# A change to a kernel

A Trainium2 kernel in raw Bass. Each change is traced through the code before it is run; then its result is given, and at the end why.

## The kernel

This version passes the check below. Parts that the changes do not touch are left out, as marked.

~~~python
from contextlib import ExitStack
import concourse.bass as bass
from concourse import mybir
ALU = mybir.AluOpType
ACT = mybir.ActivationFunctionType
AX = mybir.AxisListType
F32 = mybir.dt.float32
BF16 = mybir.dt.bfloat16
P = 128
HEADS = 16
LN_EPS = 1e-5
INT8_MAX = 127.0
TINY = 1e-12
NEG = -1.0e30
ROUND = 1.5 * 2.0 ** 23
HG = 4
CH = 512
TPC = CH // P
# ... lines 19 to 24 left out
MAX_BUFS = 4
def at_least(eng, sem, value):
    if not isinstance(value, int) or value > 0:
        eng.wait_ge(sem, value)
# ... lines 29 to 42 left out
def build(nc, x, wq, wk, wv, wo, ffn, out):
    B, T, D = x.shape
    DH = D // HEADS
    SCALE = float(DH) ** -0.5
    GROUPS = B * HEADS // HG
    CHUNKS = T // CH
    TILES = T // P
    HALVES = D // P
    GR = HG * DH
# ... lines 52 to 55 left out
    STEPS = [(c, kb) for c in range(CHUNKS) for kb in range(TPC * (c + 1))]
    NS = len(STEPS)
    FIRST = [STEPS.index((c, 0)) for c in range(CHUNKS)]
    LAST = [FIRST[c] + TPC * (c + 1) - 1 for c in range(CHUNKS)]
    PIECES = [(j, i, b, min(CH, P * (i + 1) - CH * b))
              for j in range(HG) for i in range(TILES) for b in range(i // TPC + 1)]
    NP = len(PIECES)
    PER_HEAD = NP // HG
    assert NP % MAX_BUFS == 0
    skip = lambda c, kb: P * max(0, kb - TPC * c)
    MAX_TURN_AT = NS - 5
    cols = lambda steps: sum(HG * (CH - skip(*STEPS[k])) for k in steps)
    AHEAD = 0
    while sum(w for *_, w in PIECES[:AHEAD + 1]) <= cols(range(MAX_TURN_AT, NS)):
        AHEAD += 1
    STREAM = [(1, n) for n in range(AHEAD, NP)] + [(2, n) for n in range(AHEAD)]
    QUOTA, n, seen = [], 0, 0
    for k, (c, kb) in enumerate(STEPS):
        QUOTA.append([])
        for j in range(HG):
            done = cols(range(k)) + (j + 1) * (CH - skip(c, kb))
            while n < NP and seen + PIECES[STREAM[n][1]][3] <= done + CH:
# ... lines 78 to 80 left out
    assert n == NP and QUOTA[MAX_TURN_AT][-1] >= NP - AHEAD
    XCHUNKS = B * CHUNKS
    UNITS_X, QK_UNITS = 6, 4
    PIECES_0 = sorted(PIECES, key=lambda p: p[1] // TPC)
    HEAD_DONE_0 = [max(n for n, p in enumerate(PIECES_0) if p[0] == j) + 1 for j in range(HG)]
    FRONT_QUOTA, n, seen = [], 0, 0
    total = sum(w for *_, w in PIECES)
    for m in range(XCHUNKS):
        FRONT_QUOTA.append([])
        for u in range(UNITS_X):
            share = max(0, UNITS_X * m + u + 1 - MIX_FROM) / (UNITS_X * XCHUNKS - MIX_FROM)
            while n < NP and seen < total * share:
                seen += PIECES_0[n][3]
                n += 1
            FRONT_QUOTA[m].append(n)
    assert FRONT_QUOTA[-1][-1] == NP
    LAG = 2
    ENDS = B * CHUNKS
    HALF = CH // 2
# ... lines 100 to 110 stand in the diff
    def score_slot(n):
        return n % 3
    UNITS = NS * HG + 1
    TURN_POS = (MAX_TURN_AT + 1) * HG
    def unit_pos(k, j, pieces=True):
        n = k * HG + j
        return n + 1 if n >= TURN_POS and pieces else n
# ... lines 118 to 122 left out
    def max_use(g, n):
        return NP * g + n
    qparts = nc.dram_tensor("qparts", [PARTS, B * D, T], BF16).ap()
    kparts = nc.dram_tensor("kparts", [PARTS, B * D, T], BF16).ap()
    heads_out = nc.dram_tensor("heads_out", [B * D, T], F32).ap()
    row_sums = nc.dram_tensor("row_sums", [CHUNKS, B * HEADS, CH], F32).ap()
    row_inv = nc.dram_tensor("row_inv", [CHUNKS, B * HEADS, CH], F32).ap()
    with ExitStack() as ctx:
        sb = lambda name, shape, dt: ctx.enter_context(nc.sbuf_tensor(name, shape, dt))
        sem = lambda name: ctx.enter_context(nc.semaphore(name))
        ps_max = ctx.enter_context(nc.psum_tensor("ps_max", [P, MAX_BUFS, CH], F32))
        ps_score = ctx.enter_context(nc.psum_tensor("ps_score", [P, 3, CH], F32))
# ... lines 135 to 139 left out
        wT = sb("wT", [P, 4, HALVES, D], F32)
        ffn_q = sb("ffn_q", [P, HALVES, D], BF16)
        ffn_scale = sb("ffn_scale", [P, D], F32)
        V = sb("V", [P, GROUPS, TILES, GR], F32)
        ready = sem("consts_ready")
        pe_mark, dve_mark, pool_mark = sem("pe_mark"), sem("dve_mark"), sem("pool_mark")
        with ExitStack() as c2:
            sb2 = lambda name, shape, dt: c2.enter_context(nc.sbuf_tensor(name, shape, dt))
            sem2 = lambda name: c2.enter_context(nc.semaphore(name))
            QM_words = sb2("QM", [P, HG * T // 2], F32)
            QM = QM_words[:, :].bitcast(BF16).rearrange("p (j t) -> p j t", j=HG)
            KM = sb2("KM", [P, HG, CHUNKS // 2, CH], BF16)
            QS = sb2("QS", [KROWS, CHUNKS, HG, CH], BF16)
            KS = sb2("KS", [KROWS, CHUNKS, HG, CH], BF16)
# ... lines 154 to 162 left out
            accS = sb2("accS", [P, 2, CH], F32)
            EYE = 2 * DH
            V_words = V[:, :, :, :].rearrange("p g t r -> p (g t r)")
            third = sb2("end_slots", [P, 6 * TPC * D], F32)
            W = TPC * D
            w_nat = PR_words[:, 0:5 * HALVES * D].rearrange("p (n h m) -> p n h m", n=5, h=HALVES)
            x_at = 5 * HALVES * D
# ... lines 170 to 173 left out
            ffnT = sb2("ffnT", [P, HALVES, D], F32)
            ffnT_q = sb2("ffnT_q", [P, HALVES, D], BF16)
            amax = sb2("amax", [P, HALVES], F32)
            fscale = sb2("fscale", [P, HALVES], F32)
            finv = sb2("finv", [P, HALVES], F32)
            fdiag = sb2("fdiag", [P, HALVES, P], F32)
# ... lines 180 to 201 left out
            slot = lambda m, n, shape, dt, off=0: words(pieces_of_room[m % SLOTS * 3 + n][0],
                                                        pieces_of_room[m % SLOTS * 3 + n][1] + off, shape, dt)
            o_in = lambda m: slot(m, 0, (HALVES, CH), F32)
            inv_in = lambda m: slot(m, 1, (HALVES, CH), F32)
            work = lambda m: slot(m, 2, (TPC, D), F32)
# ... lines 207 to 214 stand in the diff
            var_eps = sb2("var_eps", [P, SLOTS, 2, TPC], F32)
            rstd = sb2("rstd", [P, SLOTS, 2, TPC], F32)
            minus_half = sb2("minus_half", [P, TPH], F32)
            amax3 = sb2("amax3", [P, SLOTS, TPC], F32)
# ... lines 219 to 226 stand in the diff
            e_res = sem2("residual_added")
            e_stat = [sem2(f"stats_done{n}") for n in range(2)]
            e_mom = [sem2(f"moments_done{n}") for n in range(2)]
            e_rstd = [sem2(f"rstd_steps{n}") for n in range(2)]
            e_norm = [sem2(f"normed{n}") for n in range(2)]
# ... lines 232 to 239 left out
            QSTEPS = 3 + TPH + 1
            s_am = [sem2(f"max_operands_in{j}") for j in range(HG)]
# ... lines 242 to 248 left out
            s_reduced = sem2("max_buffer_read")
# ... lines 250 to 253 left out
            s_accS = sem2("acc_copied")
            s_masked = sem2("diagonals_masked")
            s_ost = [sem2(f"heads_stored{n}") for n in range(2)]
# ... lines 257 to 260 left out
            OST = 16 * (HG + 1)
            SPLIT = 4
# ... lines 263 to 269 left out
            with nc.Block() as block:
                @block.sync
                def _(sp):
                    def load_max_operands(g, j):
                        for h in range(2):
                            for t, (a, b) in enumerate(MAX_TERMS):
                                r = MAX_HALF * h + DH * t
                                rows = bass.ds(g * GR + j * DH, DH)
                                sp.dma_start(QM[r:r + DH, j, :], qparts[a, rows, :]).then_inc(s_am[j], 16)
# ... lines 279 to 281 left out
                    def load_stack(g, c, stack, src, terms, done):
                        for t, a in enumerate(terms):
                            sp.dma_start(stack[DH * t:DH * t + DH, c, :, :],
                                         src[a, bass.ds(g * GR, GR), c * CH:c * CH + CH]
                                         .rearrange("(j d) n -> d j n", d=DH)).then_inc(done, 16)
# ... lines 287 to 291 left out
                    def store_heads(g, c):
                        sp.wait_ge(s_accS, CHUNKS * g + c + 1)
                        for j in range(HG):
                            sp.dma_start(heads_out[bass.ds(g * GR + j * DH, DH), c * CH:c * CH + CH],
                                         accS[EYE * j:EYE * j + DH, c % 2, :]).then_inc(s_ost[c % 2], 16)
                        sp.dma_start(row_sums[c, bass.ds(g * HG, HG), :],
                                     accS[DH:P:EYE, c % 2, :]).then_inc(s_ost[c % 2], 16)
                    def group(g, first=0, pieces=True, pieces2=True):
                        def q_stack(c):
                            if pieces:
                                sp.wait_ge(s_st, score_base(g) + unit_pos(LAST[c], HG - 1) + 1)
                                load_stack(g + 1, c, QS, qparts, Q_TERMS, s_qs[c])
                        def k_stack(c):
                            if pieces:
                                sp.wait_ge(s_st, score_base(g) + unit_pos(FIRST[-1] + TPC * (c + 1) - 1, HG - 1) + 1)
                                load_stack(g + 1, c, KS, kparts, K_TERMS, s_ks[c])
                        def max_in(j):
                            if pieces2:
                                sp.wait_ge(s_reduced, head_end(g + 1, j) + 1)
                                load_max_operands(g + 2, j)
                        def max_rows(c):
                            if pieces:
                                sp.wait_ge(s_ms, SPLIT * (g + 2))
                                sp.wait_ge(s_st, score_base(g) + unit_pos(LAST[c], HG - 1) + 1)
# ... lines 316 to 347 left out
                    def store_parts(n):
                        b, c = divmod(n, CHUNKS)
                        for u in range(QK_UNITS):
                            sp.wait_ge(part3, QK_UNITS * n + u + 1)
                            r0 = b * D + u % 2 * P
                            sp.dma_start((qparts, kparts)[u // 2][:, r0:r0 + P, c * CH:c * CH + CH].rearrange("a r t -> r a t"),
                                         parts[:, n % 2, u]).then_inc(stored[n % 2], 16)
                    def load_first_operands(c):
                        sp.wait_ge(stored[c % 2], 16 * QK_UNITS * (c // 2 + 1))
                        t0 = c * CH
                        for t, (a, b) in enumerate(MAX_TERMS):
                            for h in range(2):
                                r = MAX_HALF * h + DH * t
                                sp.dma_start(QM[r:r + DH, :, t0:t0 + CH],
                                             qparts[a, 0:GR, t0:t0 + CH].rearrange("(j d) n -> d j n", d=DH))\
                                    .then_inc(s_first[c], 16)
                            r = MAX_HALF * (c % 2) + DH * t
                            sp.dma_start(KM[r:r + DH, :, c // 2, :],
                                         kparts[b, 0:GR, t0:t0 + CH].rearrange("(j d) n -> d j n", d=DH))\
                                .then_inc(s_first[c], 16)
                    def next_max_in(j):
                        sp.wait_ge(s_reduced, HEAD_DONE_0[j])
                        load_max_operands(1, j)
                    load_x(0)
                    for n, w in enumerate((wq, wk, wv, wo, ffn)):
                        sp.dma_start(w_nat[:, n], w.rearrange("(h p) m -> p h m", p=P)).then_inc(w_in[n], 16)
# ... lines 374 to 383 left out
                        if n == XCHUNKS - 2:
                            next_max_in(0)
                            next_max_in(1)
                    sp.wait_ge(s_ms, SPLIT)
                    for c in range(CHUNKS):
# ... lines 389 to 394 stand in the diff
                    nth = lambda m: m // SLOTS + 1
                    def load(m):
                        b, t0 = place(m)
                        if m == 2:
                            sp.wait_ge(s_vg, CHUNKS * GROUPS)
                        if m >= SLOTS:
# ... lines 401 to 425 stand in the diff
                    for m in range(CHUNKS):
                        sums_in(m)
                    group(GROUPS - 2, pieces2=False)
                    def store_result(e):
                        m, s = divmod(e, 2)
                        b, t0 = place(m)
                        sp.wait_ge(e_norm[1], TPH * (e + 1))
                        sp.dma_start(out[b, t0 + s * HALF:t0 + s * HALF + HALF, :].rearrange("(t p) d -> p t d", p=P),
                                     half_of(work(m), s)).then_inc(e_out[m % SLOTS], 16)
                    store_heads(GROUPS - 2, CHUNKS - 1)
                    for k in range(DONE_AT + 1):
# ... lines 437 to 444 stand in the diff
                        for m in due(k, "sums_back", CHUNK_START):
                            if m >= CHUNKS:
                                sums_back(m)
                        for m in due(k, "load", CHUNK_START):
                            if m >= EARLY_LOADS:
                                load(m)
# ... lines 451 to 457 stand in the diff
                def _(pe):
                    def turn_x(n, h):
                        if h == 0:
                            pe.wait_ge(x_in[n % 2], 16 * (n // 2 + 1))
                            at_least(pe, x_copied_v, n)
# ... lines 463 to 467 left out
                    def unit(n, u):
# ... lines 469 to 471 left out
                        if u in (1, 2):
                            at_least(pe, v_copied, 2 * n - 2 + u)
                        else:
                            at_least(pe, rest1, QK_UNITS * n + max(0, u - 2))
                        bank = ps_score[:, u % 3, :]
                        if u < QK_UNITS:
                            w, nh = divmod(u, 2)
                            for mh in range(HALVES):
                                m = pe.matmul(bank, wT[:, w, mh, nh * P:nh * P + P], xT[:, n % 2, mh, :],
                                              start=mh == 0, stop=mh == HALVES - 1)
                            m.then_inc(proj, 1)
                        else:
                            for t in range(2):
                                tile = 2 * (u - QK_UNITS) + t
                                for mh in range(HALVES):
                                    m = pe.matmul(bank[:, t * D:t * D + D], xT[:, n % 2, mh, tile * P:tile * P + P],
                                                  wT[:, 2, mh, :], start=mh == 0, stop=mh == HALVES - 1)
                            m.then_inc(v_proj, 1)
                    def ffn_weights():
                        pe.wait_ge(f_step, 12)
                        for kh in range(HALVES):
                            for nh in range(HALVES):
                                m = pe.transpose(ps_max[:, 2, :].bitcast(BF16)[:, kh * D + nh * P:kh * D + nh * P + P],
                                                 ffnT_q[:, nh, kh * P:kh * P + P], ident_b[:, :])
                        m.then_inc(f_pe, 1)
                        for nh in range(HALVES):
                            m = pe.matmul(ps_max[:, 3, nh * P:nh * P + P], ones[:, :], fdiag[:, nh, :],
# ... lines 499 to 509 left out
                    def front():
# ... lines 511 to 523 left out
                        done = 0
                        for n in range(XCHUNKS):
                            if n == 1:
                                ffn_weights()
                            for u in range(UNITS_X):
# ... lines 529 to 533 left out
                                done = FRONT_QUOTA[n][u]
# ... lines 535 to 548 left out
                    def turn_maxima(use, pos, group_no):
                        pe.wait_ge(s_comb, HG * (group_no + 1))
# ... lines 551 to 553 left out
                        pe.transpose(ps_score[0:NM, score_slot(pos), 0:P], maxes[:, :, :, :].rearrange("p c j r -> p (c j r)"),
                                     ident[:, :]).then_inc(s_st, 1)
                    def values(g, k, pieces=True):
                        c, kb = STEPS[k]
                        s = skip(c, kb)
                        pe.wait_ge(s_exp, score_base(g) + unit_pos(k, HG - 1, pieces) + 1)
                        if kb == 0:
                            at_least(pe, s_accS, CHUNKS * g + c)
# ... lines 562 to 565 left out
                        for j in range(HG):
                            m = pe.matmul(ps_acc[EYE * j:EYE * j + EYE, s:CH], VG[:, kb, j, :], PR[:, k % 4, j, 0:CH - s],
                                          start=kb == 0, stop=k == LAST[c])
                        m.then_inc(s_pv, 1)
                    def group(g, first=0, pieces=True, pieces2=True):
                        n = 0
                        for k, (c, kb) in enumerate(STEPS):
# ... lines 573 to 577 left out
                            for j in range(HG):
                                pos = unit_pos(k, j, pieces)
                                at_least(pe, s_exp, score_base(g) + pos - behind(pos) + 1)
                                bank = ps_score[:, score_slot(pos), :]
                                pe.matmul(bank[:, 0:CH - s], KS[:, kb // TPC, j, kb % TPC * P:kb % TPC * P + P],
                                          QS[:, c, j, s:CH], start=True, stop=True).then_inc(s_st, 1)
                                while n < QUOTA[k][j]:
                                    on, m = STREAM[n]
# ... lines 586 to 591 stand in the diff
                                values(g, k - LAG, pieces)
                            elif not first:
                                values(g - 1, NS + k - LAG)
                            if k == MAX_TURN_AT and pieces:
                                turn_maxima(score_base(g) + TURN_POS, TURN_POS, g + 1)
                    def end_parts(k):
                        for e in due(k, "product"):
                            m, s = divmod(e, 2)
                            pe.wait_ge(e_take, e + 1)
                            at_least(pe, e_scaled, TPH * e)
                            for t in range(TPH):
                                for h in range(HALVES):
                                    at = s * HALF + t * P
                                    y = pe.matmul(ps_max[:, 3, t * D:t * D + D], hqT(m)[:, h, at:at + P],
                                                  ffn_q[:, h, :], start=h == 0, stop=h == HALVES - 1)
                            y.then_inc(e_prod, 1)
                        for e in due(k, "turn"):
                            m, s = divmod(e, 2)
                            pe.wait_ge(e_hq, e + 1)
                            at_least(pe, e_take, e)
                            for t in range(TPH):
                                for h in range(HALVES):
# ... lines 614 to 631 stand in the diff
                    pe.wait_ge(v_copied, 2 * XCHUNKS)
                    turn_maxima(0, TURN_POS, 0)
                    for n in range(AHEAD):
                        piece(1, n)
                    group(0, first=1)
                    with pe.Fori(1, GROUPS - 2) as g:
                        group(g)
                    group(GROUPS - 2, pieces2=False)
# ... lines 640 to 647 stand in the diff
                        act.wait_ge(x_turned, 2 * n + 1)
                        at_least(act, v_proj, 2 * (n - 1))
                        act.copy(xT[:, n % 2, 0, :], ps_acc[:, :]).then_inc(x_copied_a, 1)
                    def first_part(n, u):
                        q = QK_UNITS * n + u
                        act.wait_ge(proj, q + 1)
                        if u == 0:
                            at_least(act, stored[n % 2], 16 * QK_UNITS * (n // 2))
                        act.copy(parts[:, n % 2, u, 0, :], ps_score[:, u % 3, :]).then_inc(part1, 1)
# ... lines 657 to 660 left out
                    def copy_values(n, h):
                        b, c = divmod(n, CHUNKS)
                        act.wait_ge(v_proj, 2 * n + h + 1)
                        t0 = c * TPC + 2 * h
                        act.copy(V[:, b * (GROUPS // B):(b + 1) * (GROUPS // B), t0:t0 + 2, :],
                                 ps_score[:, (QK_UNITS + h) % 3, :].rearrange("p (t g r) -> p g t r", t=2, r=GR))\
# ... lines 667 to 679 left out
                    def take_maxima(use, pos, group_no):
                        act.wait_ge(s_st, use + 1)
                        at_least(act, s_ms, SPLIT * group_no)
                        act.mul(neg_max[:, :], ps_score[0:NM, score_slot(pos), 0:P], -1.0).then_inc(s_exp, 1)
                    def copy_acc(g, c):
                        act.wait_ge(s_pv, NS * g + LAST[c] + 1)
                        at_least(act, s_ost[c % 2], OST * (CHUNKS // 2 * g + c // 2))
                        act.copy(accS[:, c % 2, :], ps_acc[:, :]).then_inc(s_accS, 1)
                    def group(g, first=0, pieces=True):
                        for k, (c, kb) in enumerate(STEPS):
                            w = CH - skip(c, kb)
                            for j in range(HG):
                                pos = unit_pos(k, j, pieces)
                                act.wait_ge(s_st, score_base(g) + pos + 1)
                                if j == 0:
                                    at_least(act, s_pv, NS * g + k - 3)
                                act.activation(PR[:, k % 4, j, 0:w], ps_score[:, score_slot(pos), 0:w], ACT.Exp,
                                               scale=SCALE).then_inc(s_exp, 1)
                                if kb == 1 and j == HG - 1 and c >= first:
                                    copy_acc(g if c else g - 1, (c - 1) % CHUNKS)
                            if not pieces:
                                end_parts(k)
                            if k == MAX_TURN_AT and pieces:
                                take_maxima(score_base(g) + TURN_POS, TURN_POS, g + 1)
                    def end_parts(k):
                        for e in due(k, "take"):
                            m, s = divmod(e, 2)
                            act.wait_ge(e_turn, e + 1)
                            act.copy(hqT(m)[:, :, s * HALF:s * HALF + HALF],
                                     ps_max[:, 2, :].bitcast(BF16)[:, 0:HALVES * HALF].rearrange("p (h n) -> p h n", h=HALVES))\
                                .then_inc(e_take, 1)
# ... lines 711 to 717 stand in the diff
                    act.wait_ge(part3, QK_UNITS * XCHUNKS)
                    group(0, first=1)
                    with act.Fori(1, GROUPS - 1) as g:
                        group(g)
                    group(GROUPS - 1, pieces=False)
                    copy_acc(GROUPS - 1, CHUNKS - 1)
                    for k in range(NS, DONE_AT + 1):
                        end_parts(k)
                @block.vector
                def _(dve):
                    def reduce(n, j, i, b, w):
                        dve.tensor_reduce(block_max[:, j, i, b:b + 1], ps_max[:, n % MAX_BUFS, 0:w], AX.X, ALU.max)\
                            .then_inc(s_reduced, 1)
# ... lines 731 to 733 left out
                    def piece(g, n):
# ... lines 735 to 737 left out
                        if (n + 1) % PER_HEAD == 0:
                            if n + 1 == PER_HEAD and not (isinstance(g, int) and g == 0):
                                dve.wait_ge(s_exp, turn_use(g - 1) + 1)
                            dve.wait_ge(s_reduced, use + 1)
                            combine(PIECES[n][0])
                    def weights():
                        for n in range(5):
                            dve.wait_ge(w_turned, n + 1)
                            dst = wT[:, n] if n < 4 else ffnT[:, :]
                            dve.tensor_copy(dst, ps_max[:, n % 2, 0:CH].rearrange("p (h n) -> p h n", h=HALVES))\
# ... lines 748 to 754 left out
                        dve.tensor_scalar(fscale[:, :], amax[:, :], TINY, 1.0 / INT8_MAX, ALU.max, ALU.mult).then_inc(f_step, 1)
                        dve.wait_ge(f_step, 3)
                        dve.reciprocal(finv[:, :], fscale[:, :]).then_inc(f_step, 1)
# ... lines 758 to 769 left out
                        for h in range(HALVES):
                            dve.tensor_scalar(fdiag[:, h, :], ident[:, :], fscale[:, h:h + 1], None, ALU.mult)\
                                .then_inc(f_step, 1)
                    def copy_x(n):
                        dve.wait_ge(x_turned, 2 * n + 2)
                        at_least(dve, v_proj, 2 * (n - 1))
                        dve.tensor_copy(xT[:, n % 2, 1, :], ps_acc[:, :]).then_inc(x_copied_v, 1)
                    def take_rest(n, u):
                        q = QK_UNITS * n + u
                        dve.wait_ge(part1, q + 1)
                        at_least(dve, part3, q + 1 - RESTS)
                        dve.tensor_tensor(rest[:, q % RESTS, :], ps_score[:, u % 3, :], parts[:, n % 2, u, 0, :], ALU.subtract)\
                            .then_inc(rest1, 1)
                    def front():
                        weights()
                        done = 0
                        for n in range(XCHUNKS):
                            if n == 1:
                                dve.wait_ge(f_pe, 1)
                                dve.tensor_copy(ffn_q[:, :, :], ps_max[:, 2, :].bitcast(BF16)[:, 0:2 * D]
                                                .rearrange("p (h n) -> p h n", h=HALVES)).then_inc(f_copied, 1)
                                dve.wait_ge(f_pe, 2)
                                dve.tensor_copy(ffn_scale[:, :], ps_max[:, 3, 0:D]).then_inc(f_copied, 1)
                            for u in range(UNITS_X):
                                for m in range(done, FRONT_QUOTA[n][u]):
                                    dve.wait_ge(s_piece, m + 1)
                                    reduce(m, *PIECES_0[m])
                                done = FRONT_QUOTA[n][u]
# ... lines 798 to 801 left out
                        dve.wait_ge(s_reduced, NP)
                        for j in range(HG):
                            combine(j)
                    dve.memset(block_max[:, :, :, :], NEG).then_inc(s_low, 1)
                    dve.wait_ge(s_low, 1)
                    front()
                    for n in range(AHEAD):
                        piece(1, n)
# ... lines 810 to 818 stand in the diff
                                piece(g + on, n)
                            if not pieces2 and place == NP // 2:
                                for m in range(CHUNKS):
                                    invert_sums(m)
                    group(0)
                    with dve.Fori(1, GROUPS - 2) as g:
                        group(g)
                    group(GROUPS - 2, pieces2=False)
                    def moments_of(src, e, which):
                        z, t0 = e // 2 % SLOTS, e % 2 * TPH
                        for t in range(t0, t0 + TPH):
                            dve.bn_stats(stats[:, z, which, t, :], src[:, t, :]).then_inc(e_stat[which], 1)
                        dve.wait_ge(e_stat[which], TPH * (e + 1))
                        for t in range(t0, t0 + TPH):
                            dve.bn_aggr(moments[:, z, which, t, :], stats[:, z, which, t, :]).then_inc(e_mom[which], 1)
                    def norm(dst, src, e, which):
                        z, t0 = e // 2 % SLOTS, e % 2 * TPH
                        dve.wait_ge(e_rstd[which], 2 * (e + 1))
                        for t in range(t0, t0 + TPH):
                            dve.tensor_scalar(dst[:, t, :], src[:, t, :], moments[:, z, which, t, 0:1], rstd[:, z, which, t:t + 1],
                                              ALU.subtract, ALU.mult).then_inc(e_norm[which], 1)
                    def quantise(e):
                        m, s = divmod(e, 2)
                        z, t0, q0 = m % SLOTS, s * TPH, QSTEPS * e
                        rows = slice(t0, t0 + TPH)
                        dve.wait_ge(e_norm[0], TPH * (e + 1))
                        dve.tensor_reduce(amax3[:, z, rows], half_of(hid(m), s), AX.X, ALU.max, apply_absolute_value=True)\
                            .then_inc(e_q, 1)
                        dve.wait_ge(e_q, q0 + 1)
                        dve.tensor_scalar(lscale[:, z, rows], amax3[:, z, rows], TINY, 1.0 / INT8_MAX, ALU.max, ALU.mult)\
                            .then_inc(e_q, 1)
                        dve.wait_ge(e_q, q0 + 2)
                        dve.reciprocal(linv[:, z, rows], lscale[:, z, rows]).then_inc(e_q, 1)
                        dve.wait_ge(e_q, q0 + 3)
                        for t in range(t0, t0 + TPH):
                            dve.tensor_scalar(work(m)[:, t, :], hid(m)[:, t, :], linv[:, z, t:t + 1], INT8_MAX,
                                              ALU.mult, ALU.min).then_inc(e_q, 1)
# ... lines 856 to 865 stand in the diff
                            dve.wait_ge(e_res2, e + 1)
                            moments_of(hid(e // 2), e, 1)
                        for e in due(k, "scale"):
                            m, s = divmod(e, 2)
                            dve.wait_ge(e_prod, e + 1)
                            for t in range(TPH):
                                at = s * TPH + t
                                dve.scalar_tensor_tensor(out=work(m)[:, at, :], in0=ps_max[:, 3, t * D:t * D + D],
                                                         scalar=lscale[:, m % SLOTS, at:at + 1], in1=ffn_scale[:, :],
                                                         op0=ALU.mult, op1=ALU.mult).then_inc(e_scaled, 1)
                        for e in due(k, "norm1"):
                            norm(hid(e // 2), work(e // 2), e, 0)
# ... lines 878 to 884 stand in the diff
                                              half_of(work(m), s), ALU.add).then_inc(e_res, 1)
                            dve.wait_ge(e_res, e + 1)
                            moments_of(work(m), e, 0)
                @block.gpsimd
                def _(pool):
                    def constants():
# ... lines 891 to 894 left out
                        pool.affine_select(out=ident[:, :], in_=ident[:, :], compare_op=ALU.not_equal, fill=1.0,
                                           base=0, pattern=[[-1, P]], channel_multiplier=1).then_inc(made, 1)
                        pool.wait_ge(made, 4)
                        pool.tensor_copy(ident_b[:, :], ident[:, :]).then_inc(ready, 1)
                        pool.affine_select(out=mask_q[:, :], in_=mask_q[:, :], compare_op=ALU.is_ge, fill=NEG,
                                           base=0, pattern=[[-1, P]], channel_multiplier=1).then_inc(ready, 1)
# ... lines 901 to 905 left out
                    def values_in(g, r):
                        pool.tensor_copy(VG[:, TPC * r:TPC * r + TPC, :, 0:DH],
                                         V[:, bass.ds(g, 1), TPC * r:TPC * r + TPC, :]
                                         .rearrange("p g t (j d) -> p (g t) j d", d=DH)).then_inc(s_vg, 1)
                    def mask(g, k, pieces):
                        wait_apart(pool, s_exp, score_base(g) + unit_pos(k, HG - 1, pieces) + 1, pool_mark)
                        block = PR[:, k % 4, :, 0:P]
                        pool.affine_select(out=block, in_=block, compare_op=ALU.is_ge, fill=0.0, base=0,
                                           pattern=[[0, HG], [1, P]], channel_multiplier=-1).then_inc(s_masked, 1)
                    def split_maxima(group_no, pos):
                        done = SPLIT * group_no
                        use = score_base(group_no - 1) + TURN_POS if pos else 0
                        for c in range(CHUNKS):
                            at_least(pool, s_mrow[c], 16 * PARTS * group_no)
                        wait_apart(pool, s_exp, use + 1, pool_mark)
                        pool.tensor_copy(max_parts[:, 0, :], neg_max[:, :]).then_inc(s_ms, 1)
                        pool.wait_ge(s_ms, done + 1)
                        pool.tensor_tensor(max_rest[:, :], neg_max[:, :], max_parts[:, 0, :], ALU.subtract).then_inc(s_ms, 1)
                        wait_apart(pool, s_ms, done + 2, pool_mark)
                        pool.tensor_copy(max_parts[:, 1, :], max_rest[:, :]).then_inc(s_ms, 1)
                        pool.wait_ge(s_ms, done + 3)
                        pool.tensor_tensor(max_parts[:, 2, :], max_rest[:, :], max_parts[:, 1, :], ALU.subtract).then_inc(s_ms, 1)
                    def group(g, first=0, pieces=True):
                        for k, (c, kb) in enumerate(STEPS):
                            if kb >= TPC * c:
                                mask(g, k, pieces)
                            if k == LAG + 1 and not first:
                                wait_apart(pool, s_pv, NS * g, pool_mark)
                                values_in(g, CHUNKS - 1)
                            r = (k - FIRST[-1] - LAG - 2) // TPC
                            if pieces and c == CHUNKS - 1 and r >= 0 and k == FIRST[-1] + TPC * (r + 1) + LAG + 1:
                                wait_apart(pool, s_pv, NS * g + FIRST[-1] + TPC * (r + 1), pool_mark)
                                values_in(g + 1, r)
                            if k == MAX_TURN_AT and pieces:
                                split_maxima(g + 1, 1)
                            if not pieces:
                                end_parts(k)
                    def rstds(e, which):
                        z, rows = e // 2 % SLOTS, slice(e % 2 * TPH, e % 2 * TPH + TPH)
                        pool.wait_ge(e_mom[which], TPH * (e + 1))
                        pool.tensor_scalar(var_eps[:, z, which, rows], moments[:, z, which, rows, 1], LN_EPS, None, ALU.add)\
                            .then_inc(e_rstd[which], 1)
                        pool.wait_ge(e_rstd[which], 2 * e + 1)
                        pool.tensor_tensor(rstd[:, z, which, rows], var_eps[:, z, which, rows], minus_half[:, :], ALU.pow)\
                            .then_inc(e_rstd[which], 1)
                    def end_parts(k):
                        for e in due(k, "rstd2"):
                            rstds(e, 1)
                        for e in due(k, "residual2"):
                            m, s = divmod(e, 2)
                            pool.wait_ge(e_scaled, TPH * (e + 1))
                            pool.tensor_tensor(half_of(hid(m), s), half_of(work(m), s), half_of(hid(m), s), ALU.add)\
                                .then_inc(e_res2, 1)
                        for e in due(k, "rstd1"):
# ... lines 960 to 969 stand in the diff
                    pool.wait_ge(s_set, 1)
                    pool.memset(KS[STACK:KROWS], 1.0).then_inc(s_set, 1)
                    pool.wait_ge(s_set, 2)
                    for n in range(XCHUNKS):
                        for u in range(QK_UNITS):
# ... lines 975 to 980 left out
                    with pool.Fori(1, GROUPS - 1) as g:
                        group(g)
                    group(GROUPS - 1, pieces=False)
                    for k in range(NS, DONE_AT + 1):
# ... lines 985 to 1000 left out
~~~

## The check

Each version is built for the chip and then run in the instruction-level simulator with its race detector on. The run must end, and the outputs must be finite and agree with the reference within bounds. A version can fail by a data race, a semaphore race, a deadlock, NaN or inf, wrong values, a read of memory that it has not written, or a refusal by the build. The simulator fills memory that was never written with NaN and refuses most reads of bytes that still belong to an earlier tile.

## Change 1, to the kernel above

~~~diff
--- before.py
+++ after.py
@@ -100,11 +100,11 @@
     TPH = HALF // P
     SLOTS = 6
     RESTS = 3
-    HALF_START = [2 + 5 * e // 2 for e in range(2 * ENDS - 2)] + [NS + 6, NS + 7]
-    CHUNK_START = HALF_START[::2]
+    HALF_START = [2 + 6 * e // 2 for e in range(2 * ENDS - 2)] + [NS + 1, NS + 2]
+    CHUNK_START = HALF_START[:-2:2] + [NS - 4]
     EARLY_LOADS = 2
-    DUE = dict(sums_in=-5, sums_back=-4, load=-3, outputs=-1, project=0, residual=1, rstd1=2, norm1=3,
-               to_int=4, turn=5, take=6, product=7, scale=8, residual2=9, moments2=10, rstd2=11, norm2=12, store=13)
+    DUE = dict(sums_in=-5, sums_back=-4, load=-3, outputs=-1, project0=0, project1=0, residual=1, rstd1=2, norm1=3,
+               to_int=5, turn=6, take=7, product=8, scale=9, residual2=10, moments2=11, rstd2=12, norm2=13, store=14)
     DONE_AT = max(HALF_START) + max(DUE.values())
     def due(k, part, starts=HALF_START):
         return [m for m, start in enumerate(starts) if start + DUE[part] == k]
@@ -207,8 +207,18 @@
             hid = lambda m: slot(m, 1, (TPC, D), F32)
             hq = lambda m: slot(m, 0, (TPC, D), BF16)
             hqT = lambda m: slot(m, 0, (HALVES, CH), BF16, W // 2)
+            spread = sb2("spread", [P, P], F32)
+            wo_last = sb2("wo_last", [P, D], F32)
+            inv_last = sb2("inv_last", [P, CH], F32)
+            e_wo = sem2("wo_last_in")
+            e_wo_set = sem2("wo_last_zeroed")
+            e_spread = sem2("sums_spread")
+            e_last = sem2("last_outputs_normalised")
             half_of = lambda tiles, s: tiles[:, s * TPH:s * TPH + TPH, :]
             NSUM = HEADS * CH // P
+            heads_in = lambda m: HEADS - HG * (m == ENDS - 1)
+            sum_rows = lambda m: heads_in(m) * CH // NSUM
+            half_rows = lambda m, h: min(P, heads_in(m) * DH - h * P)
             sums = sb2("sums", [P, SLOTS, NSUM], F32)
             stats = sb2("stats", [P, SLOTS, 2, TPC, 6], F32)
             moments = sb2("moments", [P, SLOTS, 2, TPC, 2], F32)
@@ -219,8 +229,8 @@
             lscale = sb2("lscale", [P, SLOTS, TPC], F32)
             linv = sb2("linv", [P, SLOTS, TPC], F32)
             slot_sems = lambda name: [sem2(f"{name}{n}") for n in range(SLOTS)]
-            e_sums, e_back, e_inv = slot_sems("sums_in"), slot_sems("inverses_out"), slot_sems("inverses_in")
-            e_o, e_x, e_out = slot_sems("outputs_in"), slot_sems("tokens_in"), slot_sems("results_out")
+            e_sums, e_back = slot_sems("sums_in"), slot_sems("inverses_out")
+            e_in, e_x, e_out = slot_sems("outputs_in"), slot_sems("tokens_in"), slot_sems("results_out")
             e_rec = sem2("sums_inverted")
             e_on = sem2("outputs_normalised")
             e_y = sem2("projected")
@@ -389,6 +399,10 @@
                         load_max_rows(c)
                     next_max_in(2)
                     next_max_in(3)
+                    sp.wait_ge(e_wo_set, 2)
+                    for j in range(HG):
+                        r = P - GR + j * DH
+                        sp.dma_start(wo_last[EYE * j:EYE * j + DH, :], wT[r:r + DH, 3, HALVES - 1, :]).then_inc(e_wo, 16)
                     for n in range(2):
                         sp.wait_ge(stored[n], 16 * QK_UNITS * XCHUNKS // 2)
                     place = lambda m: (m // CHUNKS, m % CHUNKS * CH)
@@ -401,25 +415,25 @@
                             sp.wait_ge(e_out[m % SLOTS], 2 * 16 * nth(m - SLOTS))
                         sp.wait_ge(e_back[m % SLOTS], 16 * nth(m))
                         for h in range(HALVES):
-                            r = b * HEADS + h * (HEADS // HALVES)
-                            sp.dma_start(inv_in(m)[:, h, :], row_inv[m % CHUNKS, r:r + HEADS // HALVES, :].unsqueeze(1)
-                                         .broadcast_to([HEADS // HALVES, DH, CH])).then_inc(e_inv[m % SLOTS], 16)
-                        sp.dma_start(o_in(m), heads_out[b * D:b * D + D, t0:t0 + CH]
-                                     .rearrange("(h p) n -> p h n", p=P)).then_inc(e_o[m % SLOTS], 16)
+                            r, n = b * HEADS + h * (HEADS // HALVES), half_rows(m, h)
+                            sp.dma_start(inv_in(m)[0:n, h, :], row_inv[m % CHUNKS, r:r + n // DH, :].unsqueeze(1)
+                                         .broadcast_to([n // DH, DH, CH])).then_inc(e_in[m % SLOTS], 16)
+                            sp.dma_start(o_in(m)[0:n, h, :], heads_out[r * DH:r * DH + n, t0:t0 + CH])\
+                                .then_inc(e_in[m % SLOTS], 16)
                         sp.dma_start(work(m), x[b, t0:t0 + CH, :].rearrange("(t p) d -> p t d", p=P))\
                             .then_inc(e_x[m % SLOTS], 16)
                     def sums_of(rows, m):
                         b, c = divmod(m, CHUNKS)
-                        return rows[c, b * HEADS:b * HEADS + HEADS, :].rearrange("h (a n) -> (h a) n", n=NSUM)
+                        return rows[c, b * HEADS:b * HEADS + heads_in(m), :].rearrange("h (a n) -> (h a) n", n=NSUM)
                     def sums_in(m):
-                        done = GROUPS // B * (m // CHUNKS + 1)
+                        done = GROUPS // B * (m // CHUNKS + 1) - (m == ENDS - 1)
                         sp.wait_ge(s_ost[m % CHUNKS % 2], OST * (CHUNKS // 2 * (done - 1) + m % CHUNKS // 2 + 1))
                         if m >= SLOTS:
                             sp.wait_ge(e_back[m % SLOTS], 16 * nth(m - SLOTS))
-                        sp.dma_start(sums[:, m % SLOTS, :], sums_of(row_sums, m)).then_inc(e_sums[m % SLOTS], 16)
+                        sp.dma_start(sums[0:sum_rows(m), m % SLOTS, :], sums_of(row_sums, m)).then_inc(e_sums[m % SLOTS], 16)
                     def sums_back(m):
                         sp.wait_ge(e_rec, 2 * (m + 1))
-                        sp.dma_start(sums_of(row_inv, m), sums[:, m % SLOTS, :]).then_inc(e_back[m % SLOTS], 16)
+                        sp.dma_start(sums_of(row_inv, m), sums[0:sum_rows(m), m % SLOTS, :]).then_inc(e_back[m % SLOTS], 16)
                     group(0, first=1)
                     with sp.Fori(1, GROUPS - 2) as g:
                         group(g)
@@ -437,8 +451,6 @@
                         for c in range(1, CHUNKS):
                             if k == FIRST[c] + 2:
                                 store_heads(GROUPS - 1, c - 1)
-                        if k == NS:
-                            store_heads(GROUPS - 1, CHUNKS - 1)
                         for m in due(k, "sums_in", CHUNK_START):
                             if m >= CHUNKS:
                                 sums_in(m)
@@ -451,7 +463,7 @@
                         for e in due(k, "store"):
                             store_result(e)
                     for n in range(2):
-                        sp.wait_ge(s_ost[n], OST * CHUNKS * GROUPS // 2)
+                        sp.wait_ge(s_ost[n], OST * (CHUNKS * GROUPS // 2 - n))
                     for n in range(SLOTS):
                         sp.wait_ge(e_out[n], 2 * 16 * len(range(n, ENDS, SLOTS)))
                 @block.tensor
@@ -586,6 +598,8 @@
                                     if pieces2 or pieces and on == 1:
                                         piece(g + on, m)
                                     n += 1
+                                if not pieces and j % 2:
+                                    project(k, j // 2)
                             if not pieces:
                                 end_parts(k)
                             if k >= LAG:
@@ -614,18 +628,45 @@
                                     y = pe.transpose(ps_max[:, 2, :].bitcast(BF16)[:, h * HALF + t * P:h * HALF + t * P + P],
                                                      half_of(hq(m), s)[:, t, h * P:h * P + P], ident_b[:, :])
                             y.then_inc(e_turn, 1)
-                        for e in due(k, "project"):
+                    def project(k, t):
+                        for e in due(k, f"project{t}"):
                             m, s = divmod(e, 2)
-                            pe.wait_ge(e_on, m + 1)
-                            if e == 0:
-                                pe.wait_ge(s_reduced, NP * GROUPS)
-                            at_least(pe, e_res, e - 1)
+                            if m == ENDS - 1:
+                                continue
+                            if t == 0:
+                                pe.wait_ge(e_on, HALVES * (m + 1))
+                                if e == 0:
+                                    pe.wait_ge(s_reduced, NP * GROUPS)
+                                at_least(pe, e_res, e - 1)
+                            for h in range(HALVES):
+                                at = s * HALF + t * P
+                                y = pe.matmul(ps_max[:, s, t * D:t * D + D], o_in(m)[:, h, at:at + P],
+                                              wT[:, 3, h, :], start=h == 0, stop=h == HALVES - 1)
+                            y.then_inc(e_y, 1)
+                    def project_last():
+                        m = ENDS - 1
+                        pe.wait_ge(e_on, HALVES * (m + 1))
+                        pe.wait_ge(e_res, 2 * m)
+                        for s in range(2):
                             for t in range(TPH):
                                 for h in range(HALVES):
-                                    at = s * HALF + t * P
-                                    y = pe.matmul(ps_max[:, s, t * D:t * D + D], o_in(m)[:, h, at:at + P],
-                                                  wT[:, 3, h, :], start=h == 0, stop=h == HALVES - 1)
-                            y.then_inc(e_y, 1)
+                                    at, n = s * HALF + t * P, half_rows(m, h)
+                                    pe.matmul(ps_max[:, s, t * D:t * D + D], o_in(m)[0:n, h, at:at + P],
+                                              wT[0:n, 3, h, :], start=h == 0, stop=False)
+                    def spread_sums():
+                        pe.wait_ge(e_wo_set, 3)
+                        pe.wait_ge(s_accS, CHUNKS * GROUPS)
+                        for s in range(2):
+                            pe.matmul(ps_score[:, s, 0:HALF], spread[:, :], accS[:, (CHUNKS - 1) % 2, s * HALF:s * HALF + HALF],
+                                      start=True, stop=True).then_inc(e_spread, 1)
+                    def finish_projection(s):
+                        pe.wait_ge(e_last, 3 * (s + 1))
+                        if s == 0:
+                            pe.wait_ge(e_wo, 16 * HG)
+                        for t in range(TPH):
+                            at = s * HALF + t * P
+                            pe.matmul(ps_max[:, s, t * D:t * D + D], accS[:, (CHUNKS - 1) % 2, at:at + P],
+                                      wo_last[:, :], start=False, stop=True).then_inc(e_y, 1)
                     front()
                     pe.wait_ge(s_set, 2)
                     pe.wait_ge(rest1, QK_UNITS * XCHUNKS)
@@ -640,8 +681,14 @@
                     group(GROUPS - 1, pieces=False, pieces2=False)
                     for k in range(NS - LAG, NS):
                         values(GROUPS - 1, k, False)
+                    project_last()
+                    spread_sums()
                     for k in range(NS, DONE_AT + 1):
                         end_parts(k)
+                        if 0 <= k - NS - 1 < 2:
+                            finish_projection(k - NS - 1)
+                        for t in range(TPH):
+                            project(k, t)
                 @block.scalar
                 def _(act):
                     def copy_x(n):
@@ -711,7 +758,7 @@
                         for e in due(k, "to_int"):
                             m, s = divmod(e, 2)
                             act.wait_ge(e_q, QSTEPS * (e + 1))
-                            act.wait_ge(e_y, 2 * m + 2)
+                            act.wait_ge(e_y, 2 * TPH * (m + 1))
                             act.activation(half_of(hq(m), s), half_of(work(m), s), ACT.Copy, bias=-ROUND).then_inc(e_hq, 1)
                     front()
                     take_maxima(0, TURN_POS, 0)
@@ -810,9 +857,10 @@
                     def invert_sums(m):
                         z = m % SLOTS
                         dve.wait_ge(e_sums[z], 16 * (m // SLOTS + 1))
-                        dve.tensor_scalar(sums[:, z, :], sums[:, z, :], TINY, None, ALU.max).then_inc(e_rec, 1)
+                        rows = sums[0:sum_rows(m), z, :]
+                        dve.tensor_scalar(rows, rows, TINY, None, ALU.max).then_inc(e_rec, 1)
                         dve.wait_ge(e_rec, 2 * m + 1)
-                        dve.reciprocal(sums[:, z, :], sums[:, z, :]).then_inc(e_rec, 1)
+                        dve.reciprocal(rows, rows).then_inc(e_rec, 1)
                     def group(g, pieces2=True):
                         for place, (on, n) in enumerate(STREAM):
                             if on == 1 or pieces2:
@@ -856,10 +904,21 @@
                         dve.wait_ge(e_q, q0 + 3 + TPH)
                         dve.tensor_scalar(half_of(work(m), s), half_of(work(m), s), -INT8_MAX, ROUND, ALU.max, ALU.add)\
                             .then_inc(e_q, 1)
+                    def normalise_last(s):
+                        cols = slice(s * HALF, s * HALF + HALF)
+                        dve.wait_ge(e_spread, s + 1)
+                        dve.tensor_scalar(inv_last[:, cols], ps_score[:, s, 0:HALF], TINY, None, ALU.max).then_inc(e_last, 1)
+                        dve.wait_ge(e_last, 3 * s + 1)
+                        dve.reciprocal(inv_last[:, cols], inv_last[:, cols]).then_inc(e_last, 1)
+                        dve.wait_ge(e_last, 3 * s + 2)
+                        dve.tensor_tensor(accS[:, (CHUNKS - 1) % 2, cols], accS[:, (CHUNKS - 1) % 2, cols], inv_last[:, cols],
+                                          ALU.mult).then_inc(e_last, 1)
                     for k in range(DONE_AT + 1):
                         for m in due(k, "sums_back", CHUNK_START):
                             if m >= CHUNKS:
                                 invert_sums(m)
+                        if 0 <= k - NS < 2:
+                            normalise_last(k - NS)
                         for e in due(k, "norm2"):
                             norm(work(e // 2), hid(e // 2), e, 1)
                         for e in due(k, "moments2"):
@@ -878,7 +937,7 @@
                             quantise(e)
                         for e in due(k, "residual"):
                             m, s = divmod(e, 2)
-                            dve.wait_ge(e_y, e + 1)
+                            dve.wait_ge(e_y, TPH * (e + 1))
                             if s == 0:
                                 dve.wait_ge(e_x[m % SLOTS], 16 * (m // SLOTS + 1))
                             dve.tensor_tensor(half_of(work(m), s), ps_max[:, s, :].rearrange("p (t d) -> p t d", d=D),
@@ -960,10 +1019,16 @@
                             rstds(e, 0)
                         for m in due(k, "outputs", CHUNK_START):
                             z = m % SLOTS
-                            pool.wait_ge(e_inv[z], 16 * HALVES * (m // SLOTS + 1))
-                            pool.wait_ge(e_o[z], 16 * (m // SLOTS + 1))
-                            pool.tensor_tensor(o_in(m), o_in(m), inv_in(m), ALU.mult).then_inc(e_on, 1)
+                            pool.wait_ge(e_in[z], 2 * 16 * HALVES * (m // SLOTS + 1))
+                            for h in range(HALVES):
+                                rows = o_in(m)[0:half_rows(m, h), h, :]
+                                pool.tensor_tensor(rows, rows, inv_in(m)[0:half_rows(m, h), h, :], ALU.mult).then_inc(e_on, 1)
                     constants()
+                    pool.memset(wo_last[:, :], 0.0).then_inc(e_wo_set, 1)
+                    pool.memset(spread[:, :], 0.0).then_inc(e_wo_set, 1)
+                    pool.wait_ge(e_wo_set, 2)
+                    pool.affine_select(out=spread[:, :], in_=spread[:, :], compare_op=ALU.not_equal, fill=1.0, base=-DH,
+                                       pattern=[[-EYE, HG], [0, EYE]], channel_multiplier=1).then_inc(e_wo_set, 1)
                     pool.memset(minus_half[:, :], -0.5).then_inc(e_half, 1)
                     pool.wait_ge(e_half, 1)
                     pool.memset(VG[:, :, :, :], 1.0).then_inc(s_set, 1)
~~~

### Trace

1. The diff, hunk by hunk.
- Schedule: `HALF_START` pitch 5/2 becomes 6/2; its last two entries become NS+1 and NS+2; `CHUNK_START` ends in NS-4; `DUE` splits `project` and moves `to_int` and later parts by one.
- Buffers `spread`, `wo_last`, `inv_last`; semaphores `e_wo`, `e_wo_set`, `e_spread`, `e_last`; helpers `heads_in`, `sum_rows`, `half_rows`.
- `e_inv` and `e_o` merge into `e_in`.
- SP: four DMAs into `wo_last`; `load`, `sums_of`, `sums_in` and `sums_back` narrowed for the last chunk; last `store_heads` dropped, final `s_ost` count lowered.
- PE: `project(k, t)` inside the group, `project_last`, `spread_sums`, `finish_projection`; banks 0 and 1 of `ps_max` and of `ps_score`.
- ACT: `to_int` waits for 2*TPH*(m+1).
- DVE: `invert_sums` on fewer rows, `normalise_last`, residual wait TPH*(e+1).
- Pool: `outputs` in two halves, memsets and an affine_select on `spread`.

2. Sizes. `ps_score.rearrange("p (t g r) -> p g t r", t=2, r=GR)` and `bank[:, t * D:t * D + D]` for two t in 512 columns fit D = 256, so HALVES = 2, DH = 16, GR = 64, EYE = 32. B and T are not printed. B = 1 would make the old `sums_in(0)` wait for all groups, before `group(GROUPS - 2)` is served on SP, so B is at least 2. The old starts 2, 4, 7, ..., with the last two at NS+6, fit B = 2 and CHUNKS = 4: NS = 4+8+12+16 = 40, ENDS = 8, e = 13 at 34, then 46 and 47. With B = 4 and CHUNKS = 4, e = 29 would start at 74, behind the "last" ones at 46. The old code fills 40 steps with 14 halves at 2.5. B = 2, T = 2048 is taken. Then GROUPS = 8, NP = 160, and 160 % 4 = 0 holds.

3. New operands. `half_rows(7, 0)` = min(128, 192) = 128, `half_rows(7, 1)` = 64; `sum_rows(7)` = 12*512/64 = 96, and 12 heads * 8 pieces = 96 rows. All compute slices start at partition 0. DMA slices of `wo_last` may start at 32j. `spread` is set where p - 16 - 32j = 0, for all 32 columns of block j: the row-sum row goes to each partition of its block. Pool touches SBUF only. Each PE output is a 256-column part of one bank. These are legal.

4. `wo_last` ordering. Is the zeroing ordered before the DMA? Pool's two memsets bring `e_wo_set` to 2, and SP has `sp.wait_ge(e_wo_set, 2)`. The reader has `pe.wait_ge(e_wo, 16 * HG)`, all four DMAs at their full counts. This closes. The new buffers take 512 + 1024 + 2048 bytes per partition; the total cannot be formed because lines that allocate other buffers are left out.

5. The new schedule by hand. `2 + 6 * e // 2` = 2 + 3e for e = 0..13: 2, 5, 8, ..., 38 (e = 12), 41 (e = 13). Then e = 14 at NS+1 = 41 and e = 15 at 42. `CHUNK_START = HALF_START[:-2:2] + [NS - 4]` takes e = 0, 2, ..., 12: 2, 8, 14, 20, 26, 32, 38, then 36 for m = 7. Chunk 7 now starts before chunk 6 (36 against 38). With the old pitch chunk 6 would have been at 32, ahead of 36.

6. First trips. Chunks 0 to 3 are inverted early, inside `group(GROUPS - 2, pieces2=False)`: `invert_sums(m)` gives two `e_rec` increments each, so `e_rec` = 8. `project0` of e = 0 at k = 2 waits for `e_on` >= 2; Pool's outputs for m = 0 at k = 1 give 2. `project1` follows at the same k and gives `e_y` = 2; the residual waits for TPH*1 = 2. `to_int` for e = 0 at k = 7 needs `e_y` >= 4, met by the projection of e = 1 at k = 5. `at_least(pe, e_res, e - 1)` keeps the two banks apart from the residual reads. The early trips close.

7. Middle trips of the sums. `sums_back` is due at start - 4: m = 4 at 22, m = 5 at 28, m = 7 at 32, m = 6 at 34. `sums_in` is due at start - 5: m = 7 at 31. On SP, `sums_in(7)` has done = 4*2 - 1 = 7 and waits on `s_ost[1]` for OST*(2*6 + 1 + 1) = 14*OST. Groups 0 to 6 give two each, 14. `e_back[1]` >= 16 comes from chunk 1. The DMA brings `e_sums[1]` to 32. SP gets through k = 31.

8. DVE at k = 32. Before it, `invert_sums` has run for 0..5, so `e_rec` = 12. `invert_sums(7)` waits for `e_sums[1]` >= 16*(7//6 + 1) = 32, met. `dve.tensor_scalar(rows, rows, TINY, None, ALU.max).then_inc(e_rec, 1)` gives 13. The next line is `dve.wait_ge(e_rec, 2 * m + 1)` = 15. Can another engine increment `e_rec`? The printed increments are only the two in `invert_sums`, both on DVE, and the remaining ones come after this wait in DVE's stream. The Trainium skill describes the VectorE queue as strict FIFO, so chunk 6's inversion, due at k = 34, cannot overtake. DVE waits for ever.

9. The consequences agree. SP at k = 32 runs `sums_back(7)`: `sp.wait_ge(e_rec, 2 * (m + 1))` = 16, never met, so `load(7)` at 33 and `sums_in(6)` at 33 are never issued. Pool's outputs for chunk 7 at k = 35 wait on `e_in[1]`, never filled.

10. Does another cycle stand independently? `project_last()` is called on PE before the loop `for k in range(NS, DONE_AT + 1)`, and waits for `e_res` >= 2*7 = 14. Residual e = 13 is the fourteenth; it needs `e_y` >= 28, from `project` of e = 13, due at k = 41. That call is in the loop behind `project_last`. PE would block here even if step 8 did not.

11. Would a race show before either? PE's wait for chunk 6, `e_on` >= 14, would be met by chunk 7's two increments, since Pool does chunk 7 at 35 and chunk 6 at 37. But chunk 7's multiply is never reached because of step 9, so this order fault stays hidden. In the last tail `normalise_last` and `finish_projection` are also never reached. Up to k = 31 nothing found is unordered.

12. Weighing. The stopped count of 13 against 15 in DVE's own stream is certain on every schedule, given the sizes of step 2, and PE's wait in `project_last` is a second cycle behind it. The `e_on` mix-up comes later and is masked. The forecast is a deadlock, first met at `invert_sums(7)`. The uncertainty left is that B and T are inferred rather than printed.

Verdict before the run: it deadlocks (chance of passing: 4 in 100).

### Result

The version deadlocked.

~~~text
DeadlockException: Deadlock detected!
simulate(): machine quiescent with 52 timeline(s) still parked — deadlock:
  core 0 I-10185: parked on SemWait { wait: SyncWait { sync_type: semaphore, id: 167, ant_name: Some("sums_inverted"), wait_mode: sem_ge_imm, wait_value: Some(15), wait_reg: None }, receive_overhead_ns: 7 }
  core 0 I-1075: parked on SemWait { wait: SyncWait { sync_type: semaphore, id: 167, ant_name: Some("sums_inverted"), wait_mode: sem_ge_imm, wait_value: Some(16), wait_reg: None }, receive_overhead_ns: 0 }
  core 0 I-10944: parked on SemWait { wait: SyncWait { sync_type: semaphore, id: 184, ant_name: Some("product_scaled"), wait_mode: sem_ge_imm, wait_value: Some(16), wait_reg: None }, receive_overhead_ns: 35 }
[cut]
~~~

## Trying a fix

Step 8 found this: the parked 15 on sums_inverted is `2 * m + 1` for chunk 7, and 16 is SP's `sums_back(7)`. Pitch 6 puts chunk 6 at 38, behind 36; pitch 5 restores the order. Also mended: `project_last` opens two sums per PSUM bank.

~~~diff
--- before.py
+++ after.py
@@ -101,5 +101,5 @@
     SLOTS = 6
     RESTS = 3
-    HALF_START = [2 + 6 * e // 2 for e in range(2 * ENDS - 2)] + [NS + 1, NS + 2]
+    HALF_START = [2 + 5 * e // 2 for e in range(2 * ENDS - 2)] + [NS + 1, NS + 2]
     CHUNK_START = HALF_START[:-2:2] + [NS - 4]
     EARLY_LOADS = 2
@@ -644,4 +644,10 @@
                                               wT[:, 3, h, :], start=h == 0, stop=h == HALVES - 1)
                             y.then_inc(e_y, 1)
+                    def part_last(s, t):
+                        m = ENDS - 1
+                        for h in range(HALVES):
+                            at, n = s * HALF + t * P, half_rows(m, h)
+                            pe.matmul(ps_max[:, s, t * D:t * D + D], o_in(m)[0:n, h, at:at + P],
+                                      wT[0:n, 3, h, :], start=h == 0, stop=False)
                     def project_last():
                         m = ENDS - 1
@@ -649,9 +655,5 @@
                         pe.wait_ge(e_res, 2 * m)
                         for s in range(2):
-                            for t in range(TPH):
-                                for h in range(HALVES):
-                                    at, n = s * HALF + t * P, half_rows(m, h)
-                                    pe.matmul(ps_max[:, s, t * D:t * D + D], o_in(m)[0:n, h, at:at + P],
-                                              wT[0:n, 3, h, :], start=h == 0, stop=False)
+                            part_last(s, 0)
                     def spread_sums():
                         pe.wait_ge(e_wo_set, 3)
@@ -666,4 +668,6 @@
                         for t in range(TPH):
                             at = s * HALF + t * P
+                            if t:
+                                part_last(s, t)
                             pe.matmul(ps_max[:, s, t * D:t * D + D], accS[:, (CHUNKS - 1) % 2, at:at + P],
                                       wo_last[:, :], start=False, stop=True).then_inc(e_y, 1)
~~~

Chunk 6 now starts at 32, before 36, and half 13 at 34, so its residual precedes `project_last`. The second `start` in a bank would have cleared the first sum's written-bits, a fault the deadlock hid; each sum now closes before the next opens. The remaining risk is a race in the tail, which the stopped run never reached, or a left-out line. Chance of passing: 85 in 100.

The patched version passed the check.

The run confirms the repaired order on the simulator; the patched version was not run on a chip. The patch cures the deadlock and gives up the wider pitch and part of an overlap: four of `project_last`'s eight matmuls now follow the `e_last` wait. "each sum now closes before the next opens" holds only within a bank: the t = 0 sums of banks 0 and 1 stay open together. No run tested the PSUM edit alone. `NS - 4` still has no assertion that keeps it behind chunk 6.

## Why change 1 failed

The deciding rule comes from the code: `2 * m + 1` treats the chunk number as the issue position. Before the change `CHUNK_START = HALF_START[::2]` took every start from one ascending list, so chunks were inverted in index order.

The third parked wait is likely Pool's `residual2` of e = 7 or PE's `product` of e = 8. Both ask for TPH*8, but `scale` of e = 7 follows the blocked inversion, so that count stays 14.

A chip would hang too, because nothing else increments the semaphore.

The trace in hindsight. The forecast was right. Step 8 decided it, on the order found in step 5; the message confirms it and step 9's SP wait.

Step 9 is false in "Pool's outputs for chunk 7 at k = 35 wait": Pool already parks at k = 33 in `residual2` of e = 7, with `e_scaled` at 14 of 16.

Step 10's second cycle is real by the code, but no run showed it: `project_last()` needs the residual of e = 13, which projects behind it. The patched version lacks it, with e = 13 at 34 inside the group. It also lacks step 11's `e_on` mix-up, with chunk 6 at 32 before chunk 7 at 36.

Step 3 calls the PE outputs legal and misses an accumulation fault in `project_last`. By the Trainium skill's PSUM page, a first matmul clears the written-bits of the whole bank in the quadrants it writes. With `start=h == 0`, the start for t = 1 clears those of t = 0, so `finish_projection` with `start=False` would overwrite the t = 0 partial sum. The deadlock hid this, and no run showed it; in the patched version t = 1 starts only after t = 0 is complete.

The shapes in step 2 were inferred; the message's counts fit chunk 7.

To carry over. When a change alters how a start table is built, list the starts and check that the increments still come in index order wherever a shared semaphore's wait value is computed from the index.
